# A change to a kernel

A Trainium2 kernel in raw Bass. Each change is traced through the code before it is run; then its result is given, and at the end why.

## The inputs

From the reference program:

~~~python
kernel_name = 'mk_flamingo_gated_d1_seqx_r8_a998d9'
~~~

The reference program's inputs, by name, type and shape:

~~~text
x: float32 [4, 256, 256]
ctx_1024: float32 [4, 256, 128]
g_xattn: float32 [1]
g_ffn: float32 [1]
L0_xattn_in_proj_w: float32 [256, 128]
L0_xattn_conv_w: float32 [256, 4]
L0_xattn_conv_b: float32 [256]
L0_xattn_x_proj_w: float32 [40, 256]
L0_xattn_dt_proj_w: float32 [256, 8]
L0_xattn_dt_proj_b: float32 [256]
L0_xattn_A_log: float32 [256, 16]
L0_xattn_D: float32 [256]
L0_ffn_gate_w: float32 [256, 8]
L0_ffn_w0: float32 [8, 256, 512]
L0_ffn_w1: float32 [8, 256, 512]
L0_ffn_wo: float32 [8, 512, 256]
L0_ffn_decoder_segment_ids: int32 [4, 256]
L0_ffn_decoder_positions: int32 [4, 256]
~~~

## The kernel

This version passes the check below. Parts that the changes do not touch are left out, as marked.

~~~python
from contextlib import ExitStack
import numpy as np
import concourse.bass as bass
from concourse import mybir
F32 = mybir.dt.float32
F32R = mybir.dt.float32r
I32 = mybir.dt.int32
U32 = mybir.dt.uint32
ALU = mybir.AluOpType
ACT = mybir.ActivationFunctionType
AX_X = mybir.AxisListType.X
P = 128
B, L, DX = 4, 256, 256
DM, DI, DS, DC, DR = 128, 256, 16, 4, 8
E, MH, TOPK = 8, 512, 2
TOK = B * L
NBLK = TOK // P
NQ = 2
QB = B // NQ
QT = QB * L
QBLK = QT // P
CH = P // DS
GRP = 64
NG = DI // GRP
TPG = GRP // CH
TPH = 2 * TPG
SLOTS = (TOK * TOPK - E) // P + E
EPS = 1e-5
PE_POST = (34, 44, 48, 51)
GATE_AT = (20, 36, 52)
RESIDUAL_AT = (38, 40)
VARIANCE_AT = 41
RSTD_AT = 43
BEST_AT = 53
PLACE_AT = 57
ROOT_AT = 42
NORM_AT = (44, 46)
XNT_AT = (48, 50)
LEAD = 4
ACT_UPPER = [(2, 1, 0), (2, 1, 1), (4, 1, 2), (4, 1, 3)] + [(4 * c + 4 + m // 2 * 2, c, m) for c in (2, 3) for m in range(4)]
POOL_LOWER = [(4, (1, 0)), (8, (1, 1)), (12, (2, 0)), (16, (2, 1)), (20, (3, 0))]
DVE_SPLIT = [(4, 1, 2), (6, 1, 3), (10, 2, None), (14, 3, None), (18, 2, 2), (18, 2, 3),
             (22, 3, 1), (22, 3, 2), (24, 3, 3)]
UNROLL = 6
DVE_EARLY = 3
DVE_MIDDLE = 5
WARM = (5, 1, 4, 3)
POOL_BLOCKS = (1, 3, 5)
DVE_BLOCKS = tuple(i for i in range(NBLK) if i not in POOL_BLOCKS)
DVE_W0 = 7
COLS = SLOTS + SLOTS % 2
AHEAD = 2
RING = 4
def build(nc, x, ctx_1024, g_xattn, g_ffn, in_proj_w, conv_w, conv_b, x_proj_w, dt_proj_w, dt_proj_b,
          A_log, D, gate_w, w0, w1, wo, out):
    stack = ExitStack()
    with stack:
        def sb(name, shape, dt=F32):
            return stack.enter_context(nc.sbuf_tensor(name, shape, dt))
        def sem(name):
            return stack.enter_context(nc.semaphore(name))
# ... lines 62 to 64 left out
        WO = sb("WO", [P, E, 4, DX])
        early = WO[:, :, :, :].rearrange("p e k n -> p (e k n)")
        taken = [0]
        def early_part(n):
            taken[0] += n
            return early[:, taken[0] - n:taken[0]]
# ... lines 71 to 75 left out
        flat = lambda t: t.rearrange("p a b -> p (a b)")
# ... lines 77 to 102 left out
        ones = sb("ones", [P, P])
        before = sb("before", [P, P])
# ... lines 105 to 134 left out
        result_id = sb("result_id", [P, NQ, TOPK, QBLK])
        iota_row = sb("iota_row", [P, P])
        spare_id = sb("spare_id", [P, 1])
        hot = sb("hot", [P, NQ, TOPK, QBLK, E])
        mask = sb("mask", [P, NQ, QBLK, E])
        rank = sb("rank", [P, NQ, QBLK, E])
        carry = sb("carry", [P, E, QBLK])
        blocksum = sb("blocksum", [P, NQ, E, QBLK])
        upto = sb("upto", [P, NQ, E, QBLK])
        count = sb("count", [P, NQ, E])
        iota_k = sb("iota_k", [P, E, NBLK])
        over = sb("over", [P, E, NBLK])
        tiles = sb("tiles", [P, E])
        tile_end = sb("tile_end", [P, E])
        first_slot = sb("first_slot", [P, E])
        iota_s = sb("iota_s", [P, SLOTS, E])
        iota_c = sb("iota_c", [P, 1, COLS])
        slot_f = sb("slot_f", [P, SLOTS])
        slot_tab = sb("slot_tab", [P, SLOTS], I32)
        picked = sb("picked", [P, NQ, TOPK, QBLK, E])
        rank_f = sb("rank_f", [P, NQ, TOPK, QBLK])
        rank_i = sb("rank_i", [P, NQ, TOPK, QBLK], I32)
        row_i = sb("row_i", [P, NQ, TOPK, QBLK], I32)
        row_f = sb("row_f", [P, NQ, TOPK, QBLK])
        tile_i = sb("tile_i", [P, NQ, TOPK, QBLK], I32)
        slot_of = sb("slot_of", [P, NQ * TOPK * QBLK])
        spare = sb("spare", [P, COLS])
        y_at = sb("y_at", [P, COLS], U32)
        x_at = sb("x_at", [P, COLS], U32)
        gap = sb("gap", [P, NBLK])
        egap = sb("egap", [P, NBLK])
        eden = sb("eden", [P, NBLK])
        wts = sb("wts", [P, TOPK, NBLK])
# ... lines 168 to 171 left out
        def overlay(name, shape, offset):
            return nc.alloc_sbuf_tensor_at(name, shape, F32R, offset=offset)
        x_tile = [spread_f[:, i * DX:(i + 1) * DX] for i in range(2)]
        row_hot = overlay("row_hot", [P, NQ * TOPK * QBLK, P], at_states)
        slot_id = overlay("slot_id", [P, NQ * TOPK * QBLK, COLS], at_hC + 2 * DX * 4)
# ... lines 177 to 186 left out
        PD = [stack.enter_context(nc.psum_tensor(f"PD{i}", [P, 512], F32)) for i in range(2)]
        PU = [stack.enter_context(nc.psum_tensor(f"PU{i}", [P, 512], F32)) for i in range(2)]
        PY = stack.enter_context(nc.psum_tensor("PY", [P, 2, QT], F32))
        PZ = [stack.enter_context(nc.psum_tensor(f"PZ{i}", [P, 512], F32)) for i in range(2)]
# ... lines 191 to 196 left out
        CONV = [bank[i] for i in (0, 1)]
        XI = [bank[i] for i in (2, 4)]
        DT = [bank[i][0:DR, :] for i in (5, 1)]
        BC = [[bank[6], bank[0]], [bank[5], bank[6]]]
        DRAW = [bank[i] for i in (3, 7, 2, 4)]
        x_rows = nc.dram_tensor("x_rows", [TOK, DX], F32, kind="Internal").ap()
        y_rows = nc.dram_tensor("y_rows", [TOPK * TOK + P, DX], F32, kind="Internal").ap()
# ... lines 204 to 220 left out
        x_stored, row_hot_ok, slot_id_ok, table_ps, y_at_ok, x_at_ok = map(
            sem, ("x_stored", "row_hot_ok", "slot_id_ok", "table_ps", "y_at_ok", "x_at_ok"))
        x2_ok, stats2_ok, std2_ok, rstd2_ok, xn_ok, xnT_ps, xnT_ok, logit_ps, logit_ok = map(
            sem, ("x2_ok", "stats2_ok", "std2_ok", "rstd2_ok", "xn_ok", "xnT_ps", "xnT_ok", "logit_ps", "logit_ok"))
        route, mask_ok, rank_ps, rank_out, egap_ok, slots_ok = map(
            sem, ("route", "mask_ok", "rank_ps", "rank_out", "egap_ok", "slots_ok"))
# ... lines 227 to 240 left out
        def part_of(c, m):
            k = m % 2
            return (d_parts, du_parts)[m // 2][:, 2 * c + k, :], (delta, du)[m // 2][c], k
        def upper(eng, copy, c, m):
            parts, src, k = part_of(c, m)
            rows = slice(GRP * k, GRP * (k + 1))
            eng.wait_ge((delta_ok, du_ok)[m // 2][c], 1)
            copy(parts[rows, :], src[rows, :]).then_inc(hi_ok[c], 1)
        def lower(eng, c, m, done):
            parts, src, k = part_of(c, m)
            rows, other = slice(GRP * k, GRP * (k + 1)), slice(GRP * (1 - k), GRP * (2 - k))
            eng.wait_ge(hi_ok[c], m + 1)
            eng.tensor_tensor(parts[other, :], src[rows, :], parts[rows, :], ALU.subtract).then_inc(done, 1)
        def split(eng, W, lo, hi, hi_ok, done, experts):
            for e in experts:
                eng.wait_ge(hi_ok, e + 1)
                eng.tensor_tensor(lo[:, e, :, :].rearrange("p k m -> p (k m)"), W[:, e, :, :].rearrange("p k m -> p (k m)"),
                                  hi[:, e, :, :].rearrange("p k m -> p (k m)"), ALU.subtract).then_inc(done, 1)
        def split_W0(eng, experts):
            split(eng, W0, W0_lo, W0_hi, W0_hi_ok, W0_split, experts)
        def split_W1(eng, experts):
            split(eng, W1, W1_lo, W1_hi, W1_hi_ok, W1_split, experts)
        def rows_hot(eng, q):
            n = TOPK * QBLK
            rf = row_f[:, q, :, :].rearrange("p k t -> p (k t)").rearrange("p (n o) -> p n o", o=1).to_broadcast((P, n, P))
            ri = iota_row[:, :].rearrange("p (o r) -> p o r", o=1).to_broadcast((P, n, P))
            eng.wait_ge(row_f_ok, q + 1)
            eng.tensor_tensor(row_hot[:, q * n:(q + 1) * n, :], ri, rf, ALU.is_equal).then_inc(row_hot_ok, 1)
        def delta_and_du(eng, c):
            eng.wait_ge(sp_ln_ok, c + 1)
            eng.wait_ge(base_ok, c + 1)
            eng.tensor_tensor(delta[c], sp_ln[c], sp_rest[c], ALU.add).then_inc(delta_ok[c], 1)
            eng.wait_ge(delta_ok[c], 1)
            eng.tensor_tensor(du[c], delta[c], u[:, c // 2, c % 2, :], ALU.mult).then_inc(du_ok[c], 1)
        @block.sync
        def _(sp):
# ... lines 277 to 351 left out
            def times_C(q, at, end):
                pool.wait_ge(bc_ok[q], 2)
                with pool.Fori(0, (end - at) // RING) as t:
                    for i in range(RING):
                        n = RING * t + (at + i)
                        pool.wait_ge(scan_done, n + 1 + AHEAD)
                        pool.wait_ge(y_done, n + 1)
                        pool.tensor_tensor(hC[:, i % 2, :], states[:, i, :], C_rep[:, q, :],
                                           ALU.mult).then_inc(hc_done, 1)
# ... lines 361 to 373 left out
            def x_gather(s):
                if s >= 2:
                    pool.wait_ge(xT_ps, s - 1)
                pool.indirect_dma_start(out=x_tile[s % 2], out_offset=None, in_=x_rows,
                                        in_offset=bass.IndirectOffsetOnAxis(ap=x_at[:, s:s + 1], axis=0)).then_inc(x_in[s % 2], 16)
# ... lines 379 to 416 left out
            def exp_table():
                act.activation(scratch[:, :], tg[0:1, 0:1], ACT.Exp).then_inc(table_ok, 1)
            def normed(b):
                act.wait_ge(rstd2_ok, 2)
                for i in range(2 * b, 2 * b + 2):
                    act.activation(xn[:, i, :], xs[:, i, :], ACT.Identity, bias=nmr[:, i:i + 1],
                                   scale=rstd[:, 1, i:i + 1]).then_inc(xn_ok, 1)
            def xnT_out(k):
                act.wait_ge(xnT_ps, k + 1)
                act.activation(xnT[:, k, :], PZ[k][:, :], ACT.Copy).then_inc(xnT_ok, 1)
            def upper_W(W, hi, e, done):
                act.activation(hi[:, e, :, :].rearrange("p k m -> p (k m)"), W[:, e, :, :].rearrange("p k m -> p (k m)"),
                               ACT.Copy).then_inc(done, 1)
            def silu_u(c):
                q, h = divmod(c, 2)
                if q:
                    act.wait_ge(taps_ok[h], DC)
                else:
                    act.wait_ge(conv_ps, c + 1)
                act.activation(u[:, q, h, :], u[:, q, h, :] if q else CONV[c], ACT.Silu, bias=cols[:, 0, h:h + 1]).then_inc(u_ok, 1)
            def silu_z(i):
                act.activation(zs[:, i, :], xs[:, i, :], ACT.Silu, bias=nmr[:, i:i + 1],
                               scale=rstd[:, 0, i:i + 1]).then_inc(zs_ok, 1)
# ... lines 440 to 467 left out
            def decay(at, end):
                with act.Fori(at // 2, end // 2) as t:
                    for i in range(2):
                        n = 2 * t + i
                        act.wait_ge(d_spread, n + 1)
                        act.wait_ge(scan_done, n + 1)
                        act.activation(dA[:, i, :].rearrange("p (b l) -> p b l", b=QB)[:, :, 1:L],
                                       PD[i][:, :].rearrange("p (b l) -> p b l", b=QB)[:, :, 1:L],
                                       ACT.Exp, scale=Aneg[:, bass.ds(n, 1)]).then_inc(exp_done, 1)
            def root(q):
                act.wait_ge(stats2_ok, (q + 1) * (2 * QBLK + 1))
                act.activation(std[:, 1, q * QBLK:(q + 1) * QBLK], vare[:, 1, q * QBLK:(q + 1) * QBLK], ACT.Sqrt).then_inc(std2_ok, 1)
# ... lines 480 to 519 left out
            def xT_out(s, i):
                act.wait_ge(xT_ps, s + 1)
                if not (isinstance(s, int) and s < 2):
                    act.wait_ge(u_ps, s - 1)
                act.activation(xT_hi[i].rearrange("p k t -> p (k t)"), bank[6][:, i * DX:(i + 1) * DX], ACT.Copy).then_inc(xT_ok, 1)
            def silu(s, i):
                act.wait_ge(g_ps, s + 1)
                if not (isinstance(s, int) and s < 2):
                    act.wait_ge(hidT_ps, s - 1)
                act.activation(hid[:, i, :], bank[i][:, :], ACT.Silu).then_inc(silu_ok, 1)
            def hidT_out(s, i):
                act.wait_ge(hidT_ps, s + 1)
                if not (isinstance(s, int) and s < 1):
                    act.wait_ge(y_ps, s)
                act.activation(hidT_hi[:, :, :].rearrange("p k t -> p (k t)"), bank[4 + i], ACT.Copy).then_inc(hidT_ok, 1)
            def WO_out(s):
                expert = act.value_load(slot_tab[0:1, bass.ds(s, 1)], min_val=0, max_val=E - 1)
                if not (isinstance(s, int) and s < 1):
                    act.wait_ge(y_ps, s)
                for h in range(2):
                    cut = slice(2 * h, 2 * h + 2)
                    act.activation(WO_hi[:, cut, :].rearrange("p k n -> p (k n)"),
                                   WO[:, bass.ds(expert, 1), cut, :].rearrange("p o k n -> p (o k n)"), ACT.Copy).then_inc(WO_ok, 1)
            def y_out_of_bank(s, i, reused):
                act.wait_ge(y_ps, s + 1)
                if reused is not None:
                    act.wait_ge(y_out[i], reused)
                act.activation(y_tile[i], bank[7][:, i * DX:(i + 1) * DX], ACT.Copy).then_inc(y_sb, 1)
            def expert_tile(s, i, reused):
                hidT_out(s, i)
                if not (isinstance(s, int) and s + 2 >= SLOTS):
                    xT_out(s + 2, i)
                if not (isinstance(s, int) and s < 1):
                    y_out_of_bank(s - 1, 1 - i, reused)
                if not (isinstance(s, int) and s + 1 >= SLOTS):
                    silu(s + 1, 1 - i)
                    WO_out(s + 1)
# ... lines 557 to 575 left out
        def _(pe):
# ... lines 577 to 606 left out
            def of_u(w, dest, q, done):
                for h in range(2):
                    mm = pe.matmul(dest, w[h], u[:, q, h, :], start=(h == 0), stop=(h == 1))
                mm.then_inc(done, 1)
            w_dt = [xprojT_dt[:, h, :] for h in range(2)]
            w_B, w_C = ([w[:, h, :, :].rearrange("p c n -> p (c n)") for h in range(2)] for w in (xprojT_B, xprojT_C))
            def delta_raw(q):
                pe.wait_ge(dt_ok, q + 1)
                for h in range(2):
                    pe.matmul(DRAW[2 * q + h], dtwT[:, h, :], dt_lo[:, q, :], start=True, stop=True).then_inc(draw_ps, 1)
# ... lines 617 to 629 left out
            def spread_tile(g, j, n):
                pe.wait_ge(exp_done, n + 1)
                pe.matmul(PD[j % 2][:, :], spread[:, j, :], d_parts[:, bass.ds(g, 1), :].rearrange("p o t -> p (o t)"),
                          start=True, stop=True).then_inc(d_spread, 1)
                pe.wait_ge(dbu_done, n + 1)
                pe.matmul(PU[j % 2][:, :], spread[:, j, :], du_parts[:, bass.ds(g, 1), :].rearrange("p o t -> p (o t)"),
                          start=True, stop=True).then_inc(du_spread, 1)
            def sum_states(h, j, n):
                pe.wait_ge(hc_done, n + 1 + RING)
                pe.matmul(PY[:, bass.ds(h, 1), :].rearrange("p o t -> p (o t)"), sum16[:, j, :], hC[:, j % 2, :],
                          start=(j == 0), stop=(j == TPH - 1)).then_inc(y_done, 1)
            def half(q, it, last=False, hooks={}):
                if q:
                    pe.wait_ge(gz_ok, it - 1)
                for j in range(TPH):
                    n = it * TPH + j
                    if j + LEAD < TPH or not last:
                        spread_tile(it * 2 + (j + LEAD) // TPG, (j + LEAD) % TPG, n + LEAD)
                    sum_states(it - 2 * q, j, n)
                    if j in hooks:
                        hooks[j]()
            def turn_gz(q):
                pe.wait_ge(gz_ok, 2 * q + 2)
                if q:
                    pe.wait_ge(rank_out, 1)
                for r in range(QB):
                    for l in range(2):
                        for h in range(2):
                            mm = pe.transpose(PZ[r][:, l * DX + h * P:l * DX + (h + 1) * P],
                                              zs[:, q * QBLK + 2 * r + h, l * P:(l + 1) * P], ident[:, :])
                    mm.then_inc(turned_ps, 1)
            def turn_xn(q):
                pe.wait_ge(xn1_ok if q else xn_ok, QBLK)
                for k in range(2):
                    for r in range(QBLK):
                        mm = pe.transpose(PZ[k][:, r * P:(r + 1) * P], xn[:, q * QBLK + r, k * P:(k + 1) * P], ident[:, :])
                    mm.then_inc(xnT_ps, 1)
            def router(q):
                pe.wait_ge(xnT1_ok if q else xnT_ok, 2)
                for r in range(QBLK):
                    for k in range(2):
                        mm = pe.matmul(PZ[1][:, r * E:(r + 1) * E], xnT[:, k, r * P:(r + 1) * P], gate_sb[:, k, :],
                                       start=(k == 0), stop=(k == 1))
                mm.then_inc(logit_ps, 1)
            def ranks(q):
                pe.wait_ge(mask_ok, q + 1)
                m = mask[:, q, :, :].rearrange("p t e -> p (t e)")
                pe.matmul(PZ[0][:, 0:QBLK * E], before[:, :], m, start=True, stop=True)
                pe.matmul(PZ[0][:, 64:64 + QBLK * E], ones[:, :], m, start=True, stop=True).then_inc(rank_ps, 1)
            pe.wait_ge(spread_ok, 1)
            pe.wait_ge(abs_ok, 4)
# ... lines 681 to 684 left out
            def parts_of(c):
                pe.wait_ge(hi_ok[c], 4)
                pe.wait_ge(pool_lo, 2 + sum(part[0] <= c for _, part in POOL_LOWER))
                pe.wait_ge(dve_lo[c], 2 if c == 0 else sum(part == c and m is not None for _, part, m in DVE_SPLIT))
            parts_of(0)
            for j in range(LEAD):
# ... lines 691 to 697 left out
            def keep_warm(n):
                for _ in range(n):
                    pe.matmul(PD[0][:, :], ident[:, :], WO[:, 0, 0:2, :].rearrange("p k n -> p (k n)"), start=True, stop=True)
            pe.wait_ge(ld["w"], 16 * 3 * E)
            pe.wait_ge(exp_done, NQ * 2 * TPH + AHEAD)
            turn_gz(1)
            keep_warm(WARM[0])
            turn_xn(1)
            router(1)
            keep_warm(WARM[1])
            ranks(1)
            keep_warm(WARM[2])
            pe.wait_ge(row_hot_ok, NQ)
            pe.wait_ge(slot_id_ok, 1)
            n = NQ * TOPK * QBLK
            for j in range(n):
                mm = pe.matmul(PZ[1][:, 0:COLS], row_hot[:, j, :], slot_id[:, j, :], start=(j == 0), stop=(j == n - 1))
            mm.then_inc(table_ps, 1)
            keep_warm(WARM[3])
            pe.wait_ge(slots_ok, 1)
            pe.wait_ge(ld["w"], 16 * 3 * E)
            def x_turn(s, i, loaded):
                pe.wait_ge(x_in[i], loaded)
                if not (isinstance(s, int) and s < 1):
                    pe.wait_ge(xT_split, s)
                for k in range(2):
                    mm = pe.transpose(bank[6][:, i * DX + k * P:i * DX + (k + 1) * P], x_tile[i][:, k * P:(k + 1) * P], ident[:, :])
                mm.then_inc(xT_ps, 1)
            def product(hi, lo, dest, i, expert, done):
                terms = [(x, w, k) for x, w in ((xT_hi, hi), (xT_hi, lo), (xT_lo, hi)) for k in range(2)]
                for n, (x, w, k) in enumerate(terms):
                    mm = pe.matmul(dest[i][:, :], x[i][:, k, :], w[:, bass.ds(expert, 1), k, :].rearrange("p o m -> p (o m)"),
                                   start=(n == 0), stop=(n == len(terms) - 1))
                mm.then_inc(done, 1)
            def gate(s, i, expert):
                pe.wait_ge(xT_split, s + 1)
                if not (isinstance(s, int) and s < 2):
                    pe.wait_ge(silu_ok, s - 1)
                product(W0_hi, W0_lo, bank[0:2], i, expert, g_ps)
            def up(s, i, expert):
                if not (isinstance(s, int) and s < 2):
                    pe.wait_ge(hid_ok, s - 1)
                product(W1_hi, W1_lo, bank[2:4], i, expert, u_ps)
            def hid_turn(s, i):
                pe.wait_ge(hid_ok, s + 1)
                if not (isinstance(s, int) and s < 2):
                    pe.wait_ge(hidT_split, s - 1)
                for k in range(4):
                    mm = pe.transpose(bank[4 + i][:, k * P:(k + 1) * P], hid[:, i, k * P:(k + 1) * P], ident[:, :])
                mm.then_inc(hidT_ps, 1)
# ... lines 748 to 761 left out
            def expert_of(s):
                return pe.value_load(slot_tab[0:1, bass.ds(s, 1)], min_val=0, max_val=E - 1)
            def step(s, i, loaded, turn=True, nxt=True):
                if nxt:
                    follows = expert_of(s + 1)
                if turn:
                    x_turn(s + 2, i, loaded)
                hid_turn(s, i)
                if nxt:
                    gate(s + 1, 1 - i, follows)
                    up(s + 1, 1 - i, follows)
                down(s, i)
# ... lines 774 to 789 left out
        def _(dve):
# ... lines 791 to 793 left out
            for h in range(2):
                for k in range(DC):
                    dve.tensor_scalar(tapw[:, h, k, :], inw[:, h, :], convw[:, h, k:k + 1], None, ALU.mult).then_inc(tapw_ok, 1)
            for q in range(NQ):
                dve.wait_ge(ctxT_ps, 4 * (q + 1))
# ... lines 799 to 805 left out
            dve.wait_ge(stats_ok, 2 * NBLK)
            dve.tensor_scalar(vare[:, 0, :], mv[:, 0, :, 1], EPS, None, ALU.add).then_inc(stats_ok, 1)
            def tap(h, back):
                q_u = u[:, 1, h, :].rearrange("p (b l) -> p b l", b=QB)
                xi = XI[h].rearrange("p (b l) -> p b l", b=QB)
                w = convw[:, h, DC - 1 - back:DC - back]
                if back == 0:
                    dve.wait_ge(xi_ps, h + 1)
                    dve.tensor_scalar(q_u, xi, w, None, ALU.mult).then_inc(taps_ok[h], 1)
                else:
                    dve.wait_ge(taps_ok[h], back)
                    dve.scalar_tensor_tensor(out=q_u[:, :, back:], in0=xi[:, :, 0:L - back], scalar=w, in1=q_u[:, :, back:],
                                             op0=ALU.mult, op1=ALU.add).then_inc(taps_ok[h], 1)
            tap(0, 0)
            tap(1, 0)
# ... lines 821 to 823 left out
            dve.scalar_tensor_tensor(out=nmr[:, :], in0=mv[:, 0, :, 0], scalar=-1.0, in1=rstd[:, 0, :],
                                     op0=ALU.mult, op1=ALU.mult).then_inc(rstd_ok, 1)
            dve.wait_ge(smallT_ps, 1)
            dve.tensor_copy(cols[:, :, :].rearrange("p v h -> p (v h)"), cols_ps).then_inc(cols_ok, 1)
# ... lines 828 to 839 left out
            def dt_out(q):
                dve.wait_ge(dt_ps, q + 1)
                dve.tensor_copy(dt_lo[:, q, :], DT[q]).then_inc(dt_ok, 1)
            def bc_out(n):
                dve.wait_ge(bc_ps, n + 1)
                dve.tensor_copy((B_rep, C_rep)[n][:, 0, :], BC[0][n]).then_inc(bc_ok[0], 1)
            def relu(c):
                dve.wait_ge(draw_ps, c + 1)
                dve.tensor_scalar(sp_relu[c], DRAW[c], cols[:, 1, c % 2:c % 2 + 1], 0.0, ALU.add, ALU.max).then_inc(relu_ok, 1)
            def rounding(q):
                for c in (2 * q, 2 * q + 1):
                    dve.wait_ge(sp_exp_ok, c + 1)
                    dve.tensor_scalar(sp_rest[c], sp_exp[c], 1.0, None, ALU.add).then_inc(one_plus, 1)
                for c in (2 * q, 2 * q + 1):
                    dve.wait_ge(one_plus, c + 1)
                    dve.scalar_tensor_tensor(out=sp_rest[c], in0=sp_rest[c], scalar=1.0, in1=sp_exp[c],
                                             op0=ALU.subtract, op1=ALU.subtract).then_inc(rest_ok, 1)
            dt_out(0)
            dt_out(1)
# ... lines 859 to 861 left out
            for k in range(NQ):
                dve.tensor_scalar(Aneg[:, k * NG * TPG:(k + 1) * NG * TPG], Aexp[:, :], -1.0, None, ALU.mult).then_inc(Aneg_ok, 1)
            relu(2)
            relu(3)
# ... lines 866 to 878 left out
            def drive(q, j, n):
                dve.wait_ge(du_spread, n + 1)
                dve.wait_ge(hc_done, n + 1)
                dve.tensor_tensor(states[:, j, :], PU[j % 2][:, :], B_rep[:, q, :], ALU.mult).then_inc(dbu_done, 1)
            def scan(j, n):
                dve.wait_ge(exp_done, n + 1 + AHEAD)
                dve.wait_ge(dbu_done, n + 1 + AHEAD)
                dve.tensor_tensor_scan(states[:, j, :], dA[:, j % 2, :], states[:, j, :], 0.0,
                                       ALU.mult, ALU.add).then_inc(scan_done, 1)
            def drive_and_scan(q, j, n):
                if q < NQ:
                    drive(q, (j + 1) % RING, n + 1)
                scan(j, n)
            def tiles_to(q, at, end):
                last = (q + 1) * 2 * TPH - 1
                turns = (min(end, last) - at) // RING
                if turns:
                    with dve.Fori(0, turns) as t:
                        for i in range(RING):
                            drive_and_scan(q, (at + i) % RING, RING * t + (at + i))
                for n in range(at + RING * turns, end):
                    drive_and_scan(q + (n == last), n % RING, n)
                return end
            def run(q, at, *work):
                for after, do in work:
                    at = tiles_to(q, at, after)
                    do()
                tiles_to(q, at, (q + 1) * 2 * TPH)
            def gated(q, h, it):
                dve.wait_ge(y_done, AHEAD + (it + 1) * TPH)
                if it:
                    dve.wait_ge(gz_ok, it)
                yb = PY[:, bass.ds(h, 1), :].rearrange("p o t -> p (o t)")
                uh = u[:, q, bass.ds(h, 1), :].rearrange("p o t -> p (o t)")
                dve.scalar_tensor_tensor(out=skip[:, :], in0=uh, scalar=cols[:, 2, bass.ds(h, 1)], in1=yb,
                                         op0=ALU.mult, op1=ALU.add).then_inc(skip_ok, 1)
                dve.wait_ge(skip_ok, it + 1)
                zh = zs[:, :, :].rearrange("p (r h) l -> p h r l", h=2)[:, bass.ds(h, 1), 2 * q:2 * q + 2, :].rearrange("p o r l -> p (o r) l")
                dve.tensor_tensor(zh, skip[:, :].rearrange("p (r l) -> p r l", r=QB), zh, ALU.mult).then_inc(gz_ok, 1)
            def residual(q, r):
                b = q * QB + r
                dve.wait_ge(turned_ps, b + 1)
                xb = xs[:, 2 * b:2 * b + 2, :].rearrange("p t d -> p (t d)")
                dve.scalar_tensor_tensor(out=xb, in0=PZ[r][:, :], scalar=tg[:, 0:1], in1=xb,
                                         op0=ALU.mult, op1=ALU.add).then_inc(x2_ok, 1)
                dve.wait_ge(x2_ok, b + 1)
                for i in range(2 * b, 2 * b + 2):
                    dve.bn_stats(stats[:, 1, i, :], xs[:, i, :]).then_inc(stats2_ok, 1)
            def variance(q):
                base = q * (2 * QBLK + 1)
                cut = slice(q * QBLK, (q + 1) * QBLK)
                dve.wait_ge(stats2_ok, base + QBLK)
                for i in range(q * QBLK, (q + 1) * QBLK):
                    dve.bn_aggr(mv[:, 1, i, :], stats[:, 1, i, :]).then_inc(stats2_ok, 1)
                dve.wait_ge(stats2_ok, base + 2 * QBLK)
                dve.tensor_scalar(vare[:, 1, cut], mv[:, 1, cut, 1], EPS, None, ALU.add).then_inc(stats2_ok, 1)
            def normed(q):
                cut = slice(q * QBLK, (q + 1) * QBLK)
                dve.wait_ge(std2_ok, q + 1)
                dve.reciprocal(rstd[:, 1, cut], std[:, 1, cut]).then_inc(rstd2_ok, 1)
                dve.wait_ge(rstd2_ok, 2 * q + 1)
                dve.scalar_tensor_tensor(out=nmr[:, cut], in0=mv[:, 1, cut, 0], scalar=-1.0, in1=rstd[:, 1, cut],
                                         op0=ALU.mult, op1=ALU.mult).then_inc(rstd2_ok, 1)
            steps = [0]
            def link(ins):
                ins.then_inc(route, 1)
                steps[0] += 1
                dve.wait_ge(route, steps[0])
            def best_two(q):
                cut = slice(q * QBLK, (q + 1) * QBLK)
                dve.wait_ge(logit_ps, q + 1)
                link(dve.tensor_copy(logits[:, cut, :].rearrange("p t e -> p (t e)"), PZ[1][:, 0:QBLK * E]))
                for r in range(QBLK):
                    ins = dve.max(top[:, q * QBLK + r, :], logits[:, q * QBLK + r, :])
                    if r < QBLK - 1:
                        ins.then_inc(route, 1)
                        steps[0] += 1
                link(ins)
                for r in range(QBLK):
                    ins = dve.max_index(topi[:, q * QBLK + r, :], top[:, q * QBLK + r, :], logits[:, q * QBLK + r, :])
                    if r < QBLK - 1:
                        ins.then_inc(route, 1)
                        steps[0] += 1
                link(ins)
                link(dve.tensor_copy(topf[:, cut, :], topi[:, cut, 0:TOPK]))
                for k in range(TOPK):
                    ins = dve.tensor_tensor(hot[:, q, k, :, :], iota_e[:, :, :], topf[:, cut, k:k + 1].to_broadcast((P, QBLK, E)), ALU.is_equal)
                    if k == 0:
                        ins.then_inc(route, 1)
                        steps[0] += 1
                link(ins)
                dve.tensor_tensor(mask[:, q, :, :], hot[:, q, 0, :, :], hot[:, q, 1, :, :], ALU.add).then_inc(mask_ok, 1)
            def places(q):
                dve.wait_ge(rank_ps, q + 1)
                dve.wait_ge(consts, 20)
                sums = blocksum[:, q, :, :]
                dve.tensor_copy(rank[:, q, :, :].rearrange("p t e -> p (t e)"), PZ[0][:, 0:QBLK * E]).then_inc(rank_out, 1)
                dve.wait_ge(rank_out, 2 * q + 1)
                dve.tensor_copy(sums, PZ[0][:, 64:64 + QBLK * E].rearrange("p (t e) -> p e t", e=E)).then_inc(rank_out, 1)
                dve.wait_ge(rank_out, 2 * q + 2)
                link(dve.tensor_tensor_scan(upto[:, q, :, :].rearrange("p e t -> p (e t)"), carry[:, :, :].rearrange("p e t -> p (e t)"),
                                            sums.rearrange("p e t -> p (e t)"), 0.0, ALU.mult, ALU.add))
                if q == 0:
                    link(dve.tensor_copy(count[:, 0, :], upto[:, 0, :, QBLK - 1]))
                else:
                    link(dve.tensor_tensor(count[:, 1, :], upto[:, 1, :, QBLK - 1], count[:, 0, :], ALU.add))
                link(dve.tensor_tensor(upto[:, q, :, :], upto[:, q, :, :], sums, ALU.subtract))
                link(dve.tensor_tensor(rank[:, q, :, :], rank[:, q, :, :], upto[:, q, :, :].rearrange("p e t -> p t e"), ALU.add))
                if q:
                    link(dve.tensor_tensor(rank[:, q, :, :], rank[:, q, :, :],
                                           count[:, 0, :].rearrange("p (o e) -> p o e", o=1).to_broadcast((P, QBLK, E)), ALU.add))
                for k in range(TOPK):
                    ins = dve.tensor_tensor(picked[:, q, k, :, :], hot[:, q, k, :, :], rank[:, q, :, :], ALU.mult)
                    if k == 0:
                        ins.then_inc(route, 1)
                        steps[0] += 1
                link(ins)
                flat_q = lambda t: t[:, q, :, :].rearrange("p k t -> p (k t)")
                link(dve.tensor_reduce(flat_q(rank_f), picked[:, q, :, :, :].rearrange("p k t e -> p (k t) e"), AX_X, ALU.add))
                link(dve.tensor_copy(rank_i[:, q, :, :], rank_f[:, q, :, :]))
                link(dve.tensor_scalar(row_i[:, q, :, :], rank_i[:, q, :, :], P - 1, None, ALU.bitwise_and))
                dve.tensor_copy(row_f[:, q, :, :], row_i[:, q, :, :]).then_inc(row_f_ok, 1)
            dve.sem_inc(dbu_done, AHEAD)
            drive(0, 0, 0)
            split_c = [(after, lambda c=c, m=m: delta_and_du(dve, c) if m is None else lower(dve, c, m, dve_lo[c]))
                       for after, c, m in DVE_SPLIT]
            run(0, 0, *sorted([*split_c, (GATE_AT[0], lambda: gated(0, 0, 0))], key=lambda w: w[0]))
            run(1, 2 * TPH, (GATE_AT[1], lambda: gated(0, 1, 1)), (RESIDUAL_AT[0], lambda: residual(0, 0)),
                (RESIDUAL_AT[1], lambda: residual(0, 1)), (VARIANCE_AT, lambda: variance(0)), (RSTD_AT, lambda: normed(0)),
                (GATE_AT[2], lambda: gated(1, 0, 2)),
                (BEST_AT, lambda: best_two(0)), (PLACE_AT, lambda: places(0)))
            gated(1, 1, 3)
            residual(1, 0)
            residual(1, 1)
            variance(1)
            normed(1)
            for i in range(QBLK, NBLK):
                dve.tensor_scalar(xn[:, i, :], xs[:, i, :], mv[:, 1, i, 0:1], rstd[:, 1, i:i + 1],
                                  ALU.subtract, ALU.mult).then_inc(xn1_ok, 1)
            dve.wait_ge(xnT_ps, 2 * NQ - 1)
            dve.tensor_copy(xnT[:, 0, :], PZ[0][:, :]).then_inc(xnT1_ok, 1)
            split_W0(dve, range(DVE_EARLY))
            best_two(1)
            rows_hot(dve, 0)
            places(1)
            rows_hot(dve, 1)
            cnt = count[:, 1, :].rearrange("p (e o) -> p e o", o=1).to_broadcast((P, E, NBLK))
            link(dve.tensor_tensor(over[:, :, :], cnt, iota_k[:, :, :], ALU.is_gt))
            link(dve.tensor_reduce(tiles[:, :], over[:, :, :], AX_X, ALU.add))
            link(dve.tensor_tensor_scan(tile_end[:, :], ones[:, 0:E], tiles[:, :], 0.0, ALU.mult, ALU.add))
            link(dve.tensor_tensor(first_slot[:, :], tile_end[:, :], tiles[:, :], ALU.subtract))
            n = NQ * TOPK * QBLK
            hot_n = hot[:, :, :, :, :].rearrange("p q k t e -> p (q k t) e")
            picked_n = picked[:, :, :, :, :].rearrange("p q k t e -> p (q k t) e")
            of_n = lambda t: t[:, :, :, :].rearrange("p q k t -> p (q k t)")
            link(dve.tensor_tensor(picked_n, hot_n, first_slot[:, :].rearrange("p (o e) -> p o e", o=1).to_broadcast((P, n, E)), ALU.mult))
            link(dve.tensor_reduce(slot_of[:, :], picked_n, AX_X, ALU.add))
            link(dve.tensor_scalar(of_n(tile_i), of_n(rank_i), P.bit_length() - 1, None, ALU.logical_shift_right))
            link(dve.tensor_copy(of_n(rank_f), of_n(tile_i)))
            link(dve.tensor_tensor(slot_of[:, :], slot_of[:, :], of_n(rank_f), ALU.add))
            wide = lambda t: t.rearrange("p (n o) -> p n o", o=1).to_broadcast((P, n, COLS))
            link(dve.tensor_tensor(slot_id[:, :, :], iota_c[:, :, :].to_broadcast((P, n, COLS)), wide(slot_of[:, :]), ALU.is_equal))
            dve.tensor_tensor(slot_id[:, :, :], slot_id[:, :, :], wide(of_n(result_id)), ALU.mult).then_inc(slot_id_ok, 1)
            dve.tensor_tensor(gap[:, :], top[:, :, 1], top[:, :, 0], ALU.subtract).then_inc(gap_ok, 1)
            link(dve.tensor_tensor(ended[:, :, :], iota_s[:, :, :],
                                   tile_end[:, :].rearrange("p (o e) -> p o e", o=1).to_broadcast((P, SLOTS, E)), ALU.is_ge))
            link(dve.tensor_reduce(slot_f[:, :], ended[:, :, :], AX_X, ALU.add))
            link(dve.tensor_scalar(slot_f[:, :], slot_f[:, :], float(E - 1), None, ALU.min))
            dve.tensor_copy(slot_tab[:, :], slot_f[:, :]).then_inc(slots_ok, 1)
            split_W0(dve, range(DVE_EARLY, DVE_MIDDLE))
            dve.wait_ge(table_ps, 1)
            link(dve.tensor_scalar(spare[:, :], PZ[1][:, 0:COLS], 0.0, spare_id[:, 0:1], ALU.is_equal, ALU.mult))
            dve.scalar_tensor_tensor(out=y_at[:, :], in0=PZ[1][:, 0:COLS], scalar=-1.0, in1=spare[:, :],
                                     op0=ALU.add, op1=ALU.add).then_inc(y_at_ok, 1)
            dve.wait_ge(y_at_ok, 1)
            dve.tensor_scalar(x_at[:, :], y_at[:, :], TOK - 1, None, ALU.bitwise_and).then_inc(x_at_ok, 1)
            dve.wait_ge(egap_ok, 1)
            link(dve.tensor_scalar(eden[:, :], egap[:, :], 1.0, None, ALU.add))
            link(dve.reciprocal(eden[:, :], eden[:, :]))
            link(dve.tensor_scalar(wts[:, 0, :], eden[:, :], tg[:, 1:2], None, ALU.mult))
            dve.tensor_tensor(wts[:, 1, :], wts[:, 0, :], egap[:, :], ALU.mult).then_inc(wts_ok, 1)
            split_W0(dve, range(DVE_MIDDLE, DVE_W0))
            def split_x(s, i):
                dve.wait_ge(xT_ok, s + 1)
                dve.tensor_tensor(xT_lo[i].rearrange("p k t -> p (k t)"), bank[6][:, i * DX:(i + 1) * DX],
                                  xT_hi[i].rearrange("p k t -> p (k t)"), ALU.subtract).then_inc(xT_split, 1)
            def hidden(s, i):
                dve.wait_ge(silu_ok, s + 1)
                dve.wait_ge(u_ps, s + 1)
                dve.tensor_tensor(hid[:, i, :], bank[2 + i][:, :], hid[:, i, :], ALU.mult).then_inc(hid_ok, 1)
            def split_hidT(s, i):
                dve.wait_ge(hidT_ok, s + 1)
                dve.tensor_tensor(hidT_lo[:, :, :].rearrange("p k t -> p (k t)"), bank[4 + i],
                                  hidT_hi[:, :, :].rearrange("p k t -> p (k t)"), ALU.subtract).then_inc(hidT_split, 1)
            def split_WO(s):
                expert = dve.value_load(slot_tab[0:1, bass.ds(s, 1)], min_val=0, max_val=E - 1)
                for h in range(2):
                    cut = slice(2 * h, 2 * h + 2)
                    dve.wait_ge(WO_ok, 2 * s + h + 1)
                    dve.tensor_tensor(WO_lo[:, cut, :].rearrange("p k n -> p (k n)"),
                                      WO[:, bass.ds(expert, 1), cut, :].rearrange("p o k n -> p (o k n)"),
                                      WO_hi[:, cut, :].rearrange("p k n -> p (k n)"), ALU.subtract).then_inc(WO_split, 1)
            split_x(0, 0)
            split_x(1, 1)
# ... lines 1083 to 1098 left out
            for n, i in enumerate(DVE_BLOCKS):
                dve.wait_ge(fetched[i // 2], 16 * TOPK)
                for k in range(TOPK):
                    if k:
                        dve.wait_ge(comb[0], n + 1)
                    dve.scalar_tensor_tensor(out=xs[:, i, :], in0=got[k][:, i, :], scalar=wts[:, k, i:i + 1],
                                             in1=xs[:, i, :], op0=ALU.mult, op1=ALU.add).then_inc(comb[k], 1)
INPUTS = ("x", "ctx_1024", "g_xattn", "g_ffn", "L0_xattn_in_proj_w", "L0_xattn_conv_w", "L0_xattn_conv_b",
          "L0_xattn_x_proj_w", "L0_xattn_dt_proj_w", "L0_xattn_dt_proj_b", "L0_xattn_A_log", "L0_xattn_D",
          "L0_ffn_gate_w", "L0_ffn_w0", "L0_ffn_w1", "L0_ffn_wo")
def kernel(**inputs):
# ... lines 1110 to 1113 left out
    for name in INPUTS:
        a = np.ascontiguousarray(inputs[name])
        arrays["in_" + name] = a
        args.append(nc.dram_tensor("in_" + name, a.shape, mybir.dt.from_np(a.dtype), kind="ExternalInput").ap())
    out = nc.dram_tensor("out", (B, L, DX), F32, kind="ExternalOutput").ap()
# ... lines 1119 to 1122 left out
~~~

## The check

Each version is built for the chip and then run in the instruction-level simulator with its race detector on. The run must end, and the outputs must be finite and agree with the reference within bounds. A version can fail by a data race, a semaphore race, a deadlock, NaN or inf, wrong values, a read of memory that it has not written, or a refusal by the build. The simulator fills memory that was never written with NaN and refuses most reads of bytes that still belong to an earlier tile.

## Change 1, to the kernel above

~~~diff
--- before.py
+++ after.py
@@ -152,6 +152,7 @@
         slot_f = sb("slot_f", [P, SLOTS])
         slot_tab = sb("slot_tab", [P, SLOTS], I32)
         picked = sb("picked", [P, NQ, TOPK, QBLK, E])
+        first_of = sb("first_of", [P, NQ * TOPK * QBLK, E])
         rank_f = sb("rank_f", [P, NQ, TOPK, QBLK])
         rank_i = sb("rank_i", [P, NQ, TOPK, QBLK], I32)
         row_i = sb("row_i", [P, NQ, TOPK, QBLK], I32)
@@ -651,7 +652,7 @@
             def turn_gz(q):
                 pe.wait_ge(gz_ok, 2 * q + 2)
                 if q:
-                    pe.wait_ge(rank_out, 1)
+                    pe.wait_ge(rank_out, 2)
                 for r in range(QB):
                     for l in range(2):
                         for h in range(2):
@@ -707,10 +708,11 @@
             keep_warm(WARM[1])
             ranks(1)
             keep_warm(WARM[2])
-            pe.wait_ge(row_hot_ok, NQ)
             pe.wait_ge(slot_id_ok, 1)
             n = NQ * TOPK * QBLK
             for j in range(n):
+                if j % (n // NQ) == 0:
+                    pe.wait_ge(row_hot_ok, j // (n // NQ) + 1)
                 mm = pe.matmul(PZ[1][:, 0:COLS], row_hot[:, j, :], slot_id[:, j, :], start=(j == 0), stop=(j == n - 1))
             mm.then_inc(table_ps, 1)
             keep_warm(WARM[3])
@@ -968,36 +970,78 @@
                         steps[0] += 1
                 link(ins)
                 dve.tensor_tensor(mask[:, q, :, :], hot[:, q, 0, :, :], hot[:, q, 1, :, :], ALU.add).then_inc(mask_ok, 1)
+            def mark(ins):
+                ins.then_inc(route, 1)
+                steps[0] += 1
+                return steps[0]
+            def need(step):
+                dve.wait_ge(route, step)
             def places(q):
+                last = q == NQ - 1
                 dve.wait_ge(rank_ps, q + 1)
                 dve.wait_ge(consts, 20)
-                sums = blocksum[:, q, :, :]
-                dve.tensor_copy(rank[:, q, :, :].rearrange("p t e -> p (t e)"), PZ[0][:, 0:QBLK * E]).then_inc(rank_out, 1)
+                sums, rk, hot_q = blocksum[:, q, :, :], rank[:, q, :, :], picked[:, q, :, :, :]
+                earlier = count[:, 0, :].rearrange("p (o e) -> p o e", o=1).to_broadcast((P, QBLK, E))
+                n = NQ * TOPK * QBLK
+                of_n = lambda t: t[:, :, :, :].rearrange("p q k t -> p (q k t)")
+                dve.tensor_copy(sums, PZ[0][:, 64:64 + QBLK * E].rearrange("p (t e) -> p e t", e=E)).then_inc(rank_out, 1)
+                in_bank = PZ[0][:, 0:QBLK * E].rearrange("p (t e) -> p t e", e=E)
+                if last:
+                    dve.tensor_tensor(rk, in_bank, earlier, ALU.add).then_inc(rank_out, 1)
+                else:
+                    dve.tensor_copy(rk, in_bank).then_inc(rank_out, 1)
                 dve.wait_ge(rank_out, 2 * q + 1)
-                dve.tensor_copy(sums, PZ[0][:, 64:64 + QBLK * E].rearrange("p (t e) -> p e t", e=E)).then_inc(rank_out, 1)
+                up = mark(dve.tensor_tensor_scan(upto[:, q, :, :].rearrange("p e t -> p (e t)"), carry[:, :, :].rearrange("p e t -> p (e t)"),
+                                                 sums.rearrange("p e t -> p (e t)"), 0.0, ALU.mult, ALU.add))
+                need(up)
+                if last:
+                    counted = mark(dve.tensor_tensor(count[:, 1, :], upto[:, q, :, QBLK - 1], count[:, 0, :], ALU.add))
+                else:
+                    counted = mark(dve.tensor_copy(count[:, 0, :], upto[:, q, :, QBLK - 1]))
+                before_block = mark(dve.tensor_tensor(sums, upto[:, q, :, :], sums, ALU.subtract))
+                if last:
+                    need(counted)
+                    cnt = count[:, 1, :].rearrange("p (e o) -> p e o", o=1).to_broadcast((P, E, NBLK))
+                    exceeded = mark(dve.tensor_tensor(over[:, :, :], cnt, iota_k[:, :, :], ALU.is_gt))
+                need(before_block)
                 dve.wait_ge(rank_out, 2 * q + 2)
-                link(dve.tensor_tensor_scan(upto[:, q, :, :].rearrange("p e t -> p (e t)"), carry[:, :, :].rearrange("p e t -> p (e t)"),
-                                            sums.rearrange("p e t -> p (e t)"), 0.0, ALU.mult, ALU.add))
-                if q == 0:
-                    link(dve.tensor_copy(count[:, 0, :], upto[:, 0, :, QBLK - 1]))
-                else:
-                    link(dve.tensor_tensor(count[:, 1, :], upto[:, 1, :, QBLK - 1], count[:, 0, :], ALU.add))
-                link(dve.tensor_tensor(upto[:, q, :, :], upto[:, q, :, :], sums, ALU.subtract))
-                link(dve.tensor_tensor(rank[:, q, :, :], rank[:, q, :, :], upto[:, q, :, :].rearrange("p e t -> p t e"), ALU.add))
-                if q:
-                    link(dve.tensor_tensor(rank[:, q, :, :], rank[:, q, :, :],
-                                           count[:, 0, :].rearrange("p (o e) -> p o e", o=1).to_broadcast((P, QBLK, E)), ALU.add))
+                ranked = mark(dve.tensor_tensor(rk, rk, sums.rearrange("p e t -> p t e"), ALU.add))
+                if last:
+                    need(exceeded)
+                    tiled = mark(dve.tensor_reduce(tiles[:, :], over[:, :, :], AX_X, ALU.add))
+                need(ranked)
                 for k in range(TOPK):
-                    ins = dve.tensor_tensor(picked[:, q, k, :, :], hot[:, q, k, :, :], rank[:, q, :, :], ALU.mult)
-                    if k == 0:
-                        ins.then_inc(route, 1)
-                        steps[0] += 1
-                link(ins)
-                flat_q = lambda t: t[:, q, :, :].rearrange("p k t -> p (k t)")
-                link(dve.tensor_reduce(flat_q(rank_f), picked[:, q, :, :, :].rearrange("p k t e -> p (k t) e"), AX_X, ALU.add))
-                link(dve.tensor_copy(rank_i[:, q, :, :], rank_f[:, q, :, :]))
-                link(dve.tensor_scalar(row_i[:, q, :, :], rank_i[:, q, :, :], P - 1, None, ALU.bitwise_and))
+                    chosen = mark(dve.tensor_tensor(picked[:, q, k, :, :], hot[:, q, k, :, :], rk, ALU.mult))
+                if last:
+                    need(tiled)
+                    ends = mark(dve.tensor_tensor_scan(tile_end[:, :], ones[:, 0:E], tiles[:, :], 0.0, ALU.mult, ALU.add))
+                need(chosen)
+                flat = lambda t: t[:, q, :, :].rearrange("p k t -> p (k t)")
+                summed = mark(dve.tensor_reduce(flat(rank_f), hot_q.rearrange("p k t e -> p (k t) e"), AX_X, ALU.add))
+                if last:
+                    need(ends)
+                    starts = mark(dve.tensor_tensor(first_slot[:, :], tile_end[:, :], tiles[:, :], ALU.subtract))
+                need(summed)
+                whole = mark(dve.tensor_copy(rank_i[:, q, :, :], rank_f[:, q, :, :]))
+                if last:
+                    need(starts)
+                    hot_n = hot[:, :, :, :, :].rearrange("p q k t e -> p (q k t) e")
+                    first = mark(dve.tensor_tensor(first_of[:, :, :], hot_n, first_slot[:, :].rearrange("p (o e) -> p o e", o=1).to_broadcast((P, n, E)), ALU.mult))
+                need(whole)
+                in_tile = mark(dve.tensor_scalar(row_i[:, q, :, :], rank_i[:, q, :, :], P - 1, None, ALU.bitwise_and))
+                before_it = mark(dve.tensor_scalar(tile_i[:, q, :, :], rank_i[:, q, :, :], P.bit_length() - 1, None, ALU.logical_shift_right))
+                if last:
+                    need(first)
+                    slots = mark(dve.tensor_reduce(slot_of[:, :], first_of[:, :, :], AX_X, ALU.add))
+                need(before_it)
+                before_it = mark(dve.tensor_copy(rank_f[:, q, :, :], tile_i[:, q, :, :]))
                 dve.tensor_copy(row_f[:, q, :, :], row_i[:, q, :, :]).then_inc(row_f_ok, 1)
+                if last:
+                    need(max(slots, before_it))
+                    link(dve.tensor_tensor(slot_of[:, :], slot_of[:, :], of_n(rank_f), ALU.add))
+                    wide = lambda t: t.rearrange("p (n o) -> p n o", o=1).to_broadcast((P, n, COLS))
+                    link(dve.tensor_tensor(slot_id[:, :, :], iota_c[:, :, :].to_broadcast((P, n, COLS)), wide(slot_of[:, :]), ALU.is_equal))
+                    dve.tensor_tensor(slot_id[:, :, :], slot_id[:, :, :], wide(of_n(result_id)), ALU.mult).then_inc(slot_id_ok, 1)
             dve.sem_inc(dbu_done, AHEAD)
             drive(0, 0, 0)
             split_c = [(after, lambda c=c, m=m: delta_and_du(dve, c) if m is None else lower(dve, c, m, dve_lo[c]))
@@ -1022,23 +1066,6 @@
             rows_hot(dve, 0)
             places(1)
             rows_hot(dve, 1)
-            cnt = count[:, 1, :].rearrange("p (e o) -> p e o", o=1).to_broadcast((P, E, NBLK))
-            link(dve.tensor_tensor(over[:, :, :], cnt, iota_k[:, :, :], ALU.is_gt))
-            link(dve.tensor_reduce(tiles[:, :], over[:, :, :], AX_X, ALU.add))
-            link(dve.tensor_tensor_scan(tile_end[:, :], ones[:, 0:E], tiles[:, :], 0.0, ALU.mult, ALU.add))
-            link(dve.tensor_tensor(first_slot[:, :], tile_end[:, :], tiles[:, :], ALU.subtract))
-            n = NQ * TOPK * QBLK
-            hot_n = hot[:, :, :, :, :].rearrange("p q k t e -> p (q k t) e")
-            picked_n = picked[:, :, :, :, :].rearrange("p q k t e -> p (q k t) e")
-            of_n = lambda t: t[:, :, :, :].rearrange("p q k t -> p (q k t)")
-            link(dve.tensor_tensor(picked_n, hot_n, first_slot[:, :].rearrange("p (o e) -> p o e", o=1).to_broadcast((P, n, E)), ALU.mult))
-            link(dve.tensor_reduce(slot_of[:, :], picked_n, AX_X, ALU.add))
-            link(dve.tensor_scalar(of_n(tile_i), of_n(rank_i), P.bit_length() - 1, None, ALU.logical_shift_right))
-            link(dve.tensor_copy(of_n(rank_f), of_n(tile_i)))
-            link(dve.tensor_tensor(slot_of[:, :], slot_of[:, :], of_n(rank_f), ALU.add))
-            wide = lambda t: t.rearrange("p (n o) -> p n o", o=1).to_broadcast((P, n, COLS))
-            link(dve.tensor_tensor(slot_id[:, :, :], iota_c[:, :, :].to_broadcast((P, n, COLS)), wide(slot_of[:, :]), ALU.is_equal))
-            dve.tensor_tensor(slot_id[:, :, :], slot_id[:, :, :], wide(of_n(result_id)), ALU.mult).then_inc(slot_id_ok, 1)
             dve.tensor_tensor(gap[:, :], top[:, :, 1], top[:, :, 0], ALU.subtract).then_inc(gap_ok, 1)
             link(dve.tensor_tensor(ended[:, :, :], iota_s[:, :, :],
                                    tile_end[:, :].rearrange("p (o e) -> p o e", o=1).to_broadcast((P, SLOTS, E)), ALU.is_ge))
~~~

### Trace

1. Hunks in order.
 - New SBUF tensor `first_of`, [P, 16, 8] F32, 512 bytes per partition.
 - `turn_gz(1)` waits for `rank_out` 2 instead of 1, before writing PZ[0] and PZ[1].
 - The table matmuls: `row_hot_ok` is waited at 1 before j=0 and at 2 before j=8. `slot_id_ok` is waited first.
 - `places(q)` is rewritten with `mark`/`need`. It touches `rank_out`, `route`, PZ[0], blocksum, upto, count, rank, picked, rank_f, rank_i, row_i, tile_i and row_f. For q=1 it also touches over, tiles, tile_end, first_slot, first_of, slot_of and slot_id.
 - The block after `rows_hot(dve, 1)` that did the slot work is removed.

2. Space and names. `first_of` costs 512 bytes. The full total cannot be formed, since lines 62 to 134 are partly left out. The overlays use `at_states` and `at_hC`, whose definitions are not printed. Inside `places`, `flat`, `n`, `of_n` and `wide` are locals, and `flat` is assigned before its use there, so the outer `flat` is not disturbed. After the removed block, the printed lines use none of `cnt`, `n`, `hot_n`, `picked_n`, `of_n` or `wide` before rebinding (`for n, i in enumerate(DVE_BLOCKS)`). Lines 1083 to 1098 are not shown.

3. `turn_gz(1)` and PZ[0]. In `places(0)` the sums copy gives `rank_out` 1 and the rank copy gives 2. Both read PZ[0]. With the order swapped, a wait for 1 would no longer name the rank read, and the wait for 2 covers both. Can it hang? `places(0)` runs at position 57 in `run(1, ...)`, ahead of `gated(1, 1, 3)`, and needs only `rank_ps` 1 from the PE's `ranks(0)`. That call is in the left-out hooks, but the wait for it is unchanged. The PE already needed `gz_ok` 4, which comes later in DVE order. No cycle is added.

4. `places(1)`, bank reads. The sums copy gives `rank_out` 3 and `tensor_tensor(rk, in_bank, earlier, ALU.add)` gives 4. Operand legality: one input is in PSUM and the other is SBUF `count[:, 0, :]` broadcast to [P, 4, 8], so there is only one PSUM tensor. Is `count[:, 0, :]` complete? It was written in `places(0)` as `counted`, and `need(before_block)` there waits for a later route value on the same FIFO engine. Closed. Does anything overwrite PZ[0] during the reads? If `bank` follows the eight PSUM banks in order, PZ[0] is bank 6, and `x_turn` writes it only after `slots_ok`, issued long after `wait_ge(rank_out, 4)`.

5. `wait_ge(rank_out, 2 * q + 1)` is issued with two increments in flight. Can the wrong one meet it? Both come from DVE instructions, and the Trainium skill's PSUM page calls the VectorE queue strict FIFO. The first increment to land is the sums copy. The unchanged `rounding` has the same form: two `one_plus` increments, then a wait for the first. For the rank copy there is a separate `wait_ge(rank_out, 2 * q + 2)` before `ranked`. That engine-attached increments mean completion is stated on the same page.

6. The route numbers for q=1, with base S.
 - `up` = S+1, `counted` = S+2, `before_block` = S+3, `exceeded` = S+4, `ranked` = S+5, `tiled` = S+6.
 - The two picked writes are S+7 and S+8, so `chosen` = S+8.
 - `ends` = S+9, `summed` = S+10, `starts` = S+11, `whole` = S+12, `first` = S+13.
 - `in_tile` = S+14, first `before_it` = S+15, `slots` = S+16, second `before_it` = S+17.
 Every `route` increment in the printed code is a DVE one, and each call site runs once, in Python order. Both calls lie outside the DVE `Fori`, since `run` calls `do()` after `tiles_to`.

7. First half of the dependencies. The scan reads sums (`rank_out` 3 waited) and writes upto. After `need(S+1)`, `counted` reads upto and `before_block` writes `upto - sums` onto sums. The scan has finished reading sums, and an equal-address in-place subtraction is elementwise. upto is not overwritten now, so `counted` in flight beside it has no write hazard. `need(S+2)` precedes the over comparison, which reads `count[:, 1, :]`. `need(S+3)` and `rank_out` 4 precede `ranked`, which reads sums and rk. `need(S+4)` precedes the reduction of over. `need(S+5)` precedes the picked products, which read rk. All reads are covered.

8. Second half. `need(S+6)` precedes the tile_end scan. `need(S+8)` covers both picked slices before `summed`; `hot_q` is really picked's slice, so the reduction reads the products. `need(S+9)` precedes first_slot. `need(S+10)` precedes rank_i. `need(S+11)` precedes `first_of = hot * first_slot`, with hot of both quarters linked in `best_two`, as its printed lines show. `need(S+12)` precedes the two integer operations on rank_i. `need(S+13)` precedes the reduction of first_of.

9. Is rank_f overwritten too early? The second `before_it` writes `rank_f[:, q]` from tile_i. Its earlier reader was `whole`, S+12, already waited, and tile_i is S+15, waited by `need(before_it)`. That same wait covers `in_tile` at S+14, so `row_f` reads finished row_i. The last `need(max(S+16, S+17))` waits for both slot_of and the rank_f copy. `of_n(rank_f)` also reads quarter 0. Its tile numbers were written in `places(0)` by a marked instruction, many route waits earlier. No hole appears.

10. For q=0: up, counted, before_block, ranked, two picked, summed, whole, in_tile, before_it, before_it. Every `last`-only name is used only under `if last`. The final copy of rank_f is unwaited inside the call, but `best_two(1)` links past it.

11. Values. Old rank was bank + (upto - sums) + count0. New rank is (bank + count0) + (upto - sums). These are small integers, exact in fp32. count1 is upto's last column plus count0, as before. first_of equals the old picked_n product. Tile number and row come from the same rank_i by shift and mask. slot_id ends as is_equal times result_id, as before.

12. slot_id and row_hot overlays. slot_id, 16*24*4 = 1536 bytes over the hC area, is now written before `rows_hot(dve, 1)`. The old users of hC are the PE state sums. `gated(1, 1, 3)` waited `y_done` for `AHEAD + 4 * TPH`, all of them, before any of this. The Pool products feeding them are finished too. row_hot slices 8 to 15 are still written by `rows_hot(dve, 1)` after `row_f_ok` 2.

13. PE table loop, n=16, n//NQ=8. At j=0 it waits `row_hot_ok` 1, and slices 0 to 7 are written by `rows_hot(dve, 0)`. j=7 uses quarter 0. At j=8 it waits 2. All of slot_id is covered by `slot_id_ok`. PZ[1] is written from j=0 while DVE may still be running `rows_hot(1)`, which reads no PSUM. The last DVE read of PZ[1], the logits copy, was linked before `places(1)`. `start` only at j=0 keeps one group, and no warm matmul falls inside it. The DVE reaches `rows_hot(1)` without waiting on the PE's table, so the mid-group wait ends.

14. Constants. `places` now reads iota_k, iota_c and result_id itself, after `wait_ge(consts, 20)`. Their writers are left out. The removed code read them after that same wait with no other for them, so coverage is unchanged. `ended` reads tile_end, complete at S+9.

15. Weighing. The riskiest new access is the reuse of `rank_f[:, q]` for tile numbers beside `whole`, closed by `need(whole)` before it; next is the split `row_hot_ok` wait, closed by the wait at j=8. What remains open is 512 bytes of SBUF and the unseen lines. The forecast is a pass.

Verdict before the run: it passes the check (chance of passing: 90 in 100).

### Result

The version passed the check.

## Why change 1 passed

A near version failed with a data race:

~~~text
RaceCondition: Single-core race (core 0)
READ(first_of) without proper synchronization with prior op WRITE(first_of) which is DVE instruction #314, but this READ is only synchronized with DVE instructions through #313.
Prior Instruction I-3530 : DVE TensorTensor wait:S[route]>=46 out=[dt.float32@first_of_set:[[128, 128], [1, 128]]] in=[dt.float32@hot_set:[[128, 128], [1, 128]], dt.float32@first_slot_set:[[8, 128], [0, 16], [1, 8]]] op=AluOpType.mult  update:S[route]++1
Current Instruction I-3534 : DVE TensorReduce out=[dt.float32@slot_of_set:[[16, 128], [1, 16]]] in=[dt.float32@first_of_set:[[128, 128], [8, 16], [1, 8]]] op=AluOpType.add axis=AxisListType.X  update:S[route]++1
~~~

From that version to this one:

~~~diff
--- before.py
+++ after.py
@@ -1032,4 +1032,5 @@
                 before_it = mark(dve.tensor_scalar(tile_i[:, q, :, :], rank_i[:, q, :, :], P.bit_length() - 1, None, ALU.logical_shift_right))
                 if last:
+                    need(first)
                     slots = mark(dve.tensor_reduce(slot_of[:, :], first_of[:, :, :], AX_X, ALU.add))
                 need(before_it)
~~~

The riskiest spot is the interleaving in `places(1)`: links that each waited on the instruction before become `mark`/`need` pairs, so each reader must wait for its own producer's number or a later one. The `first_of` product waits for `need(starts)`, and its reduction into `slot_of` waits for `need(first)`.

The route count fits the message. `best_two` adds 12 per call and `places(0)` adds 11, so `places(1)` starts from 35. `starts` is 46, the wait printed on I-3530; `whole` is 47 and `first` is 48.

The near version lacks only `need(first)`. The newest wait ahead of its reduction is then `need(whole)`, 47, which leaves the writer of `first_of` uncovered. The message says this: I-3534 is synchronized through DVE #313, and the write is #314. With `need(first)` the wait is 48.

The deciding rule comes from the message: a DVE read needs a wait or an explicit drain that covers the DVE write, and program order does not count. The skill's VectorE page agrees that a same-engine read-after-write is not made safe by the DRAIN. It also measures that one intervening DVE op removes the stale read, and `in_tile` and the shift stand between here. Whether the near version would harm a chip is not run.

The trace in hindsight. Step 8 decided it: `need(S+13)` ahead of the reduction of `first_of` is exactly the line that the near version lacks. Step 6's numbering recounts correctly from 35, giving 48 for `first`. Step 15 ranked the reuse of `rank_f` and the split `row_hot_ok` wait as riskiest, while the near run broke at `first_of`, already closed in step 8.

Step 2 (SBUF total and later uses of names), step 3 (the hooks), step 12 (the overlay offsets) and step 14 (writers of the constants) rested partly on left-out lines. The pass settles for the simulator that the build fits and that no race was reported there.

To carry over. When a chain of linked VectorE instructions is interleaved with numbered waits, number every increment and check that each reader's newest wait reaches its own producer's number; intervening instructions of the other chain do not supply that wait.
